# A change to a kernel

A Trainium2 kernel in Tile. Each change is traced through the code before it is run; then its result is given, and at the end why.

## The inputs

From the reference program:

~~~python
kernel_name = 'mk_gnn_preln_d1_gnn_r16_673c24'
~~~

The reference program's inputs, by name, type and shape:

~~~text
x: float32 [1024, 512]
src: int32 [16384]
dst: int32 [16384]
L0_gnn_cond: float32 [16, 256, 512]
L0_gnn_bn_w: float32 [512]
L0_gnn_bn_b: float32 [512]
L0_gnn_gcn_in_w: float32 [512, 512]
L0_gnn_gcn_in_b: float32 [512]
L0_gnn_gcn_out_w: float32 [512, 512]
L0_gnn_gcn_out_b: float32 [512]
L0_gnn_Wq: float32 [4, 512, 512]
L0_gnn_Wk: float32 [4, 512, 512]
L0_gnn_Wv: float32 [4, 512, 512]
L0_gnn_Wo: float32 [4, 512, 512]
L0_gnn_ln2_w: float32 [4, 512]
L0_gnn_ln2_b: float32 [4, 512]
L0_gnn_ln3_w: float32 [4, 512]
L0_gnn_ln3_b: float32 [4, 512]
L0_gnn_geglu_w: float32 [4, 512, 4096]
L0_gnn_geglu_b: float32 [4, 4096]
L0_gnn_ffo_w: float32 [4, 2048, 512]
L0_gnn_ffo_b: float32 [4, 512]
~~~

## The kernel

This version passes the check below. Parts that the changes do not touch are left out, as marked.

~~~python
from contextlib import ExitStack, contextmanager, nullcontext
import concourse.bass as bass
import concourse.tile as tile
from concourse import mybir
from concourse.masks import make_identity
from concourse._compat import with_exitstack
F32 = mybir.dt.float32
F16 = mybir.dt.float16
BF16 = mybir.dt.bfloat16
F32R = mybir.dt.float32r
I32 = mybir.dt.int32
AF = mybir.ActivationFunctionType
OP = mybir.AluOpType
AX = mybir.AxisListType
P = 128
EPS = 1e-5
RSQRT_SEED = float(0x5F3759DF)
TINY = 2.0 ** -12
# ... lines 19 to 46 left out
):
    nc = tc.nc
    N, D = x.shape
    E = src.shape[0]
    BS, M, DC = cond.shape
    L = Wq.shape[0]
    DFF = ffo_w.shape[1]
# ... lines 54 to 56 left out
    KC = D // P
    HP = H // 2
    ET = E // P
# ... lines 60 to 64 left out
    const = ctx.enter_context(tc.tile_pool(name="const", bufs=1))
# ... lines 66 to 68 left out
    rows = ctx.enter_context(tc.tile_pool(name="rows", bufs=1))
# ... lines 70 to 73 left out
    def waiting_for(ins, engine):
        traced = nc.cur_bb.bb.instructions
        n = len(traced)
        yield
        for i in traced[n:]:
            if i.engine == engine:
                tc.add_manual_dep(i, ins.ins.name, mybir.DependencyInfo(
                    mybir.DependencyClass.Sync, mybir.DependencyReason.DATA))
    def bank(name):
        return psum.tile([P, 512], F32, tag="bank", name=name)
    def t512(name, dtype=F32):
        return work.tile([P, 512], dtype, tag="t512", name=name)
# ... lines 86 to 136 left out
    def scaled(xts, mv, rstd, name, to=None):
# ... lines 138 to 157 left out
    gcols = const.tile([P, L * 2 * DFF // P], F32, name="gcols")
# ... lines 159 to 229 left out
    def multiply(to, left, right, cols_of, start, each=lambda ins: ins):
# ... lines 231 to 245 left out
    def begin(l, g, x, of, s1, behind=None):
# ... lines 247 to 255 left out
    gp = graph.enter_context(tc.tile_pool(name="graph", bufs=1))
# ... lines 257 to 297 left out
    high = gp.tile([ET, P], F32, name="high")
# ... lines 299 to 314 left out
    pc = bank("pc")
# ... lines 316 to 330 left out
    (_, load_act, load_pe, load_dve, _), (unsorted,) = nc.values_load_multi_w_load_instructions(total_out, min_val=0,
                                                                   max_val=2 * P)
# ... lines 333 to 380 left out
        for _ in project_steps(*args):
# ... lines 382 to 391 left out
    sums = slot("sums")
# ... lines 393 to 403 left out
        hot = gp.tile([P, P], BF16, tag="low", name=name, bufs=5)
# ... lines 405 to 410 left out
        nc.scalar.activation(off, off, AF.Relu, bias=1.0, scale=-1.0)
# ... lines 412 to 416 left out
    def count(t):
        if t % 8 == 0:
            lows.update(zip(range(t + 4, t + 8), low_hots(t + 4, 4)))
        low = lows.pop(t) if t in lows else low_hot(t, f"lo_{t}")
# ... lines 421 to 423 left out
        for j in touched(t):
            begun = j in acc
# ... lines 426 to 445 left out
    def count_any():
        pe = bank("edges_any")
        for i, of in enumerate((edges_f[:, 2, :], high)):
# ... lines 449 to 454 left out
        for quarter in range(4):
            of = [bank(f"ca_{quarter}_{s}") for s in range(4)]
            n0 = quarter * 2 * P
            for t in range(ET):
                low = low_hot(t, f"la_{quarter}_{t}")
# ... lines 460 to 509 left out
    begun = {"k0": begin(0, 0, "kT", of_k(blocks_of_w(raw_wk), conds[0, 0]), firsts[:, 0, :],
# ... lines 511 to 518 left out
        for _ in steps:
# ... lines 520 to 528 left out
    with waiting_for(rsqrt.first, mybir.EngineType.PE):
# ... lines 530 to 533 left out
    def aggregate(parts, name, emit):
        for ds in [(0, 1), *((d,) for d in range(2, NB))]:
            pa = [bank(f"agg_{name}_{d}") for d in ds]
            for s in range(NB):
                for d, to in zip(ds, pa):
                    for i, part in enumerate(parts):
# ... lines 540 to 544 left out
    def aggregate_turned(pa, counts, parts, sources, half, stop):
        for k in range(KC):
            for s in sources:
                for i, part in enumerate(parts):
# ... lines 549 to 553 left out
            yield k
    def add_left_turned(left, rows, pas):
        for d in range(NB):
            nc.sync.dma_start(left.rearrange("p a b -> p (a b)"), left_dram[d])
            c0 = d % 4 * P
            for k in range(KC):
# ... lines 560 to 565 left out
    parts_pool = graph.enter_context(tc.tile_pool(name="parts", bufs=NB))
    high_rows = [parts_pool.tile([P, 512], F32, tag="high", name=f"high_{nb}") for nb in range(NB)]
    parts_in = of_twelve_bits(high_rows), of_twelve_bits(rows_of("hs_low"))
    for nb in range(NB):
        own, hi = hs_in[nb], high_rows[nb]
        if nb == NB - 1:
            nc.scalar.mul(own, own, root[:, nb:nb + 1])
            nc.scalar.copy(parts_in[0][nb], own)
            last_low = nc.gpsimd.tensor_tensor(parts_in[1][nb], own, hi, OP.subtract)
        else:
            nc.scalar.mul(parts_in[0][nb], own, root[:, nb:nb + 1])
            nc.vector.scalar_tensor_tensor(parts_in[1][nb], own, root[:, nb:nb + 1], hi,
                                           OP.mult, OP.subtract)
    nc.gpsimd.tensor_copy(dinv, root)
    with tc.issue_after(last_low.ins):
        sum_cond(0, turned[0])
    def into_h(d, pa):
        nc.vector.scalar_tensor_tensor(h[d], pa, root[:, d:d + 1], h[d], OP.mult, OP.add)
    def acc_tile(name):
        return accs.tile([P, 512], F32, tag="acc", name=name)
    def norm(blocks, name):
        return dict(zip(blocks, normalised([h[nb] for nb in blocks], name)))
    def turn(xn, to_halves, c0, wcol, bcol, name, by=(0, 1)):
        pt = transposed(xn, name)
        for k in range(KC):
# ... lines 591 to 593 left out
            if by[k % 2]:
                nc.vector.tensor_scalar(to, of, w, b, OP.mult, OP.add)
            else:
                nc.scalar.activation(to, of, AF.Identity, bias=b, scale=w)
    def weight_sums(w, name):
        s = slots_of(2, name)
        blk = blocks_of_w(w)
        s1, s2, s4 = (halves_of(s[i // 2][:, i % 2, :]) for i in range(3))
        weight_sums.last = sums_of_a(nc.gpsimd, *blk, s1, s2, s4)
        weight_sums.spare = s[1][:, 1, :]
        return [blk[0], blk[1], s4, blk[3], s1, s2, blk[2]]
    def seven(name, product, c11, c12, c21, c22, s1=None, beside=lambda ins: None,
              late=lambda: None):
        b, c, d = (bank(f"{n}_{name}") for n in ("pb", "pc", "pd"))
        begun = s1 is not None
        if not begun:
            a = bank(f"pa_{name}")
            product(0, a, True)
            s1 = acc_tile(f"s1_{name}")
            nc.scalar.copy(s1, a)
        product(5, b, True)
        u2 = acc_tile(f"u2_{name}")
        nc.vector.tensor_tensor(u2, b, s1, OP.add)
        product(6, c, True)
        u3 = acc_tile(f"u3_{name}")
        nc.vector.tensor_tensor(u3, c, u2, OP.add)
        product(4, d, True)
        beside(nc.vector.tensor_tensor(c22, halves_of(d), halves_of(u3), OP.add))
        if not begun:
# ... lines 623 to 626 left out
        nc.vector.tensor_tensor(c21, halves_of(c), halves_of(u2), OP.add)
        product(2, d, False)
        return nc.vector.tensor_tensor(c12, halves_of(d), halves_of(u2), OP.add)
    def keys(l, g, wk, begun=None, *beside):
        kT, s1 = begun or (slots_of(2, f"kT_{l}_{g}"), None)
        return kT, seven(f"k_{l}_{g}", of_k(wk, conds[l, g]), *blocks_out(kT), s1, *beside)
    def values(l, g, wv, begun=None, **also):
        v, s1 = begun or (slots_of(2, f"v_{l}_{g}"), None)
# ... lines 635 to 641 left out
    def scores(l, g, qT, kT):
        c0 = (g % 4) * P
        probs = {}
        banks = [bank(f"sc_{l}_{g}_{u}") for u in range(4)]
        halves = (1, 0) if g and g % 2 == 0 else (0, 1)
        for c2 in halves:
            for a in range(2):
                for j in range(2):
                    pj = slice(j * DH, (j + 1) * DH)
                    for b in range(2):
                        with tc.issue_after(mix.last.ins) if g else nullcontext():
# ... lines 653 to 656 left out
        for u in (2 * c2 + j for c2 in halves for j in range(2)):
# ... lines 658 to 660 left out
            pr = t512(f"pr_{l}_{g}_{u}")
            pr3 = pr.rearrange("p (a m) -> p a m", a=2)
            tot = small.tile([P, 2], F32, tag="tot", name=f"tot_{l}_{g}_{u}")
            for a in range(2):
                nc.scalar.activation(pr3[:, a, :], ps3[:, a, :], AF.Exp,
                                     bias=nmax[:, a:a + 1], accum_out=tot[:, a:a + 1])
            inv = small.tile([P, 2], F32, tag="inv", name=f"inv_{l}_{g}_{u}")
            nc.vector.reciprocal(inv, tot)
            for a in range(2):
                scores.last = nc.vector.tensor_scalar(pr3[:, a, :], pr3[:, a, :], inv[:, a:a + 1],
                                                      None, OP.mult)
            probs[u] = pr
        return probs
    def mix(l, g, probs, v, between=lambda: None):
        oT = t512(f"oT_{l}_{g}")
        po = bank(f"po_{l}_{g}")
        def weigh(c2, pTs):
            for a in range(2):
                c = 2 * c2 + a
                for b in range(2):
                    for m in range(MB):
                        for j in range(2):
                            n0 = c * P + b * NPG
                            at = (a * MB + m) * P + b * NPG
                            mix.last = nc.tensor.matmul(
# ... lines 686 to 689 left out
        last = None
        for c2 in dict.fromkeys(u // 2 for u in probs):
            pTs = []
            for j in range(2):
                u = 2 * c2 + j
                pt = transposed(probs[u], f"pr_{l}_{g}_{u}")
                pT = t512(f"pT_{l}_{g}_{u}")
# ... lines 697 to 701 left out
            if last is not None:
                between()
                weigh(*last)
            last = (c2, pTs)
        weigh(*last)
        nc.vector.tensor_copy(oT, po)
        return oT
    def attn_out(l, g, oT, wo):
        pw = bank(f"pw_{l}_{g}")
# ... lines 711 to 714 left out
    def wo_sums(wo):
        b11, b12, b21, b22 = (wo[k][:, :, d * M:(d + 1) * M] for k in range(2) for d in range(2))
        sums = four_wide("wo_sums")
        t1, t2, t3, t4 = (halves_of(sums[:, i, :]) for i in range(4))
        for to, of, less in ((t1, b12, b11), (t3, b22, b12), (t2, b22, t1), (t4, b21, t2)):
            nc.gpsimd.tensor_tensor(to, of, less, OP.subtract)
        return [b11, b21, b22, t4, t1, t2, t3]
    def pair_sums(l, g, oTs):
# ... lines 723 to 725 left out
        s, more = acc_tile(f"os_{n}"), acc_tile(f"om_{n}")
        s1, s2, s4 = (halves_of(x) for x in (s[:, :M], s[:, M:], more[:, :M]))
        t.tensor_tensor(s1, a21, a22, OP.add)
        t.tensor_tensor(a21, a11, a21, OP.subtract)
        t.tensor_tensor(s2, s1, a11, OP.subtract)
        t.tensor_tensor(s4, a12, s2, OP.subtract)
        return [a11, a12, s4, a22, s1, s2, a21], more[:, M:], acc_tile(f"ou_{n}")
    def attn_out_pair(g, left, p1, kept, right, ab, cd, each=lambda ins: ins):
# ... lines 734 to 736 left out
        def product(i, to, start):
            multiply(to, left[i], right[i], [(0, P, 0, M)], start, each)
        u2, p7 = kept[:, :M], kept[:, M:]
# ... lines 740 to 743 left out
        yield
# ... lines 745 to 747 left out
        nc.vector.tensor_tensor(u2, b, p1, OP.add)
        t.tensor_tensor(p7, p7, u2, OP.add)
        t.tensor_tensor(h22, p7, h22, OP.add)
        yield
# ... lines 752 to 755 left out
        t.tensor_tensor(h21, u2, h21, OP.add)
        yield
        product(2, d, False)
        nc.vector.tensor_tensor(h12, d, h12, OP.add)
        t.tensor_tensor(h12, u2, h12, OP.add)
# ... lines 761 to 766 left out
        return load_w(ffo_w[l][r * D:(r + 1) * D, :], f"wff_{l}_{r}")
    def geglu_weights(l, r, wval, wgate):
        s = slots_of(3, f"ges_{l}_{r}")
        sums_of_a(nc.gpsimd, *wval, *wgate, *s)
        return order7([*wval, *wgate], *s)
    def out_weights(t, l, r, wff):
        s = slots_of(2, f"wffs_{l}_{r}")
        b11, b12, b21, b22 = (wff[k][:, :, d * M:(d + 1) * M] for k in range(2) for d in range(2))
        t1, t2, t4 = (halves_of(s[i // 2][:, i % 2, :]) for i in range(3))
        sums_of_b(t, b11, b12, b21, b22, t1, t2, t4)
        return [b11, b21, b22, t4, t1, t2, b12]
    class Quad:
        def __init__(self, l, r, c, left, right, f):
# ... lines 780 to 788 stand in the diff
            self.s1 = acc_tile(f"gs1_{self.n}")
            nc.scalar.copy(self.s1, self.a)
        def second(self):
            self.product(1, self.a, False)
# ... lines 793 to 821 stand in the diff
        sums_of_a(t, *blk, s1, s2, s4)
        return order7(blk, s1, s2, s4)
    def quarters(room):
        return [room[:, k, j * M:(j + 1) * M] for k in range(2) for j in range(2)]
    def inner_right(t, b11, b12, b21, b22, rooms):
        t1, t2, t3, t4 = rooms
        for to, of, less in ((t1, b12, b11), (t3, b22, b12), (t2, b22, t1), (t4, b21, t2)):
            t.tensor_tensor(to, of, less, OP.subtract)
        return [b11, b21, b22, t4, t1, t2, t3]
    INNER = (0, 5), (6, 4)
    def inner_lefts(left, rooms):
        return {i: inner_left(nc.gpsimd, left[i], *rooms[3 * n:3 * n + 3])
                for n, i in enumerate(INNER[0] + INNER[1])}
    def inner_right_of(i, right, rooms):
        return inner_right(nc.gpsimd, *quarters(right[i]), rooms)
    class InStep:
        def seven_of(self, two):
            a, b, c, d = (bank(f"{self.x}{y}_{self.n}_{two[0]}") for y in "abcd")
            w = self.w
            s1, u2 = self.sums(two)
            def product(k, to, start):
                for n, i in enumerate(two):
                    left, right = self.step(i, k)
                    tc.keep_in_program_order(
                        nc.tensor.matmul(to[:, n * M:(n + 1) * M], left, right,
                                         start=start and n == 0, stop=True, skip_group_check=True))
            def add(to, x, y):
                return nc.vector.tensor_tensor(to, halves_of(x), halves_of(y), OP.add)
# ... lines 850 to 852 left out
            add(halves_of(u2), b, s1)
            product(6, c, True)
            add(halves_of(s1), c, u2)
# ... lines 856 to 860 left out
            add(w[1][:, :, :M], c, u2)
            product(2, d, False)
            self.last = add(w[0][:, :, M:], d, u2)
            return (a, b, c, d), [[x[:, n, :] for x in w] for n in range(2)]
        def sums(self, two):
            return [acc_tile(f"{self.x}{y}_{self.n}_{two[0]}") for y in "su"]
        def run(self, meanwhile=lambda: None, beside=lambda *banks: iter(())):
# ... lines 868 to 874 left out
            others = beside(x, y)
            for q in (1, 0):
                self.product(1, 1 - q, a[1 - q])
                nc.vector.tensor_tensor(w5[q], c[q], w5[q], OP.add)
                nc.scalar.copy(d[q], w5[q])
                self.first(1 - q, a[1 - q])
                self.upper(q, d[q], w7[q])
                next(others, None)
            with tc.issue_after(self.last.ins):
                meanwhile()
            for q in range(2):
                self.product(3, q, c[q])
                self.lower(q, c[q], w7[q], a[q])
                next(others, None)
            for q in range(2):
# ... lines 890 to 907 stand in the diff
        pin(nc.gpsimd.tensor_tensor(s.bitcast(F32R), h, l, OP.subtract))
    def columns_of(t):
        return t.rearrange("p (b k c) -> p b k c", k=2, c=P)
    def flat(t):
        return t.rearrange("p a b -> p (a b)")
    class Chunk:
        def __init__(self, l, r, c):
            self.n, self.c = f"{l}_{r}_{c}", c
            self.cv = l * 2 * DFF // P + r * KC + c
            self.x = [flat(slot(f"gxa_{self.n}")), t512(f"gxb_{self.n}")]
            if c % 2 == 0:
                tag = ("row", "last")[c // 2]
                Chunk.room = rows.tile([P, D], F32, tag=tag, name=f"gy_{self.n}")
            self.last = columns_of(Chunk.room)[:, c % 2]
            for k, n in enumerate((2, 1)):
# ... lines 923 to 927 left out
            self.parts = [None, None]
        def sums(self):
            a, b = (columns_of(x) for x in self.x)
            for to, x, y, op in ((a[:, 3], a[:, 2], b[:, 1], OP.add),
                                 (a[:, 2], a[:, 0], a[:, 2], OP.subtract),
                                 (a[:, 1], a[:, 3], a[:, 0], OP.subtract),
                                 (self.last, b[:, 0], a[:, 1], OP.subtract)):
                pin(nc.gpsimd.tensor_tensor(to, x, y, op))
        def split(self, low):
            if low:
                to = [t512(f"g{n}b_{self.n}") for n in "hls"]
            else:
                to = [flat(slot(f"g{n}a_{self.n}")) for n in "hls"]
            split_left(self.x[low], *to)
            self.parts[low] = [columns_of(t.bitcast(F32R)) for t in to]
        def part(self, i, which):
            n = SPLIT.index(i)
            return self.parts[n // 4][which][:, n % 4]
        def multiply(self, i, which, to, start, stop):
            for k in range(2):
                pin(nc.tensor.matmul(to, self.part(i, which)[:, k, :],
                                     self.rights[i][which].bitcast(F32R)[:, k, :],
                                     start=start and k == 0, stop=stop and k == 1,
                                     skip_group_check=True))
        def begin(self, i):
            to = self.banks[i] = bank(f"g{i}_{self.n}")
# ... lines 954 to 956 left out
        def scale(self, i):
            to = self.begin(i)
            pin(nc.scalar.mul(to, to, 1.0 + TINY))
        def scale_onto(self, i, term):
            to = self.begin(i)
            pin(nc.vector.scalar_tensor_tensor(to, to, 1.0 + TINY, term, OP.mult, OP.add))
# ... lines 963 to 966 left out
        def gate(self, to, of):
            cg = self.cv + DFF // P
            pin(nc.scalar.activation(to, of, AF.Gelu, bias=gcols[:, cg:cg + 1]))
        def steps(self, sum_next, split_low):
            n, bias = self.n, gcols[:, self.cv:self.cv + 1]
            def add(to, x, y):
                pin(nc.vector.tensor_tensor(to, x, y, OP.add))
# ... lines 974 to 976 left out
            yield
            s1, u2, u3 = (acc_tile(f"g{x}_{n}") for x in ("s1", "u2", "u3"))
            pin(nc.scalar.copy(s1, self.end(0)))
            self.scale(6)
            yield
            add(u2, self.end(5), s1)
            yield
            sum_next()
            self.scale(4)
            add(u3, self.end(6), u2)
            self.scale_onto(1, s1)
            g1 = acc_tile(f"g1_{n}")
            d = self.end(4)
            add(g1, d, u3)
            self.gate(g1, g1)
            self.scale_onto(3, u3)
            split_low()
            yield
            a = self.end(1)
            yield
            g0 = acc_tile(f"g0_{n}")
            self.gate(g0, self.end(3))
            for k in range(2):
                pin(nc.tensor.matmul(d, self.last[:, k, :], self.rights[2][:, k, :], start=False,
                                     stop=k == 1, skip_group_check=True))
            f0, f1 = self.f.of(self.c)
            pin(nc.vector.scalar_tensor_tensor(f0, a, bias, g0, OP.add, OP.mult))
            add(d, d, u2)
            yield
            pin(nc.vector.scalar_tensor_tensor(f1, d, bias, g1, OP.add, OP.mult))
    class KeyPair(InStep):
        x = "k"
        def __init__(self, l, g, wk, lefts, rights, right):
            self.n, self.left, self.right = f"{l}_{g}", wk, right
            self.inner = lefts, rights
            self.w = slots_of(2, f"kw_{l}_{g}")
            self.kT = slots_of(4, f"kT_{l}_{g}")
            self.su = [acc_tile(f"k{y}_{self.n}") for y in "su"]
        def sums(self, two):
            return self.su
        def step(self, i, k):
            lefts, rights = self.inner
            return lefts[i][k], rights[i][k]
        def product(self, i, q, to):
            for k in range(2):
                for n, right in enumerate(self.right):
                    tc.keep_in_program_order(
                        nc.tensor.matmul(to[:, n * M:(n + 1) * M],
                                         self.left[i][:, k, q * P:(q + 1) * P],
                                         right[i][:, k, :], start=False, stop=k == 1,
                                         skip_group_check=True))
        def to(self, d, q, b):
            return self.kT[2 * d + q][:, :, b * M:(b + 1) * M]
        def of(self, n):
            return lambda c2, a: self.kT[2 * c2 + a][:, n, :]
# ... lines 1032 to 1041 left out
        of = conds[l, g], conds[l, g + 1]
        return {i: inner_right(nc.gpsimd, *(x[i][:, k, :] for k in range(2) for x in of), quarters(room))
                for i, room in zip(INNER[0] + INNER[1], rooms)}
    class Gated:
        def __init__(self, l, r):
            self.n, self.tiles, self.s = f"{l}_{r}", [], None
        def of(self, c):
            if c == len(self.tiles):
                self.tiles.append(slot(f"fT_{self.n}_{c}"))
            return [self.tiles[c][:, i, :] for i in range(2)]
        def sums(self, c, t=nc.vector, each=lambda ins: ins):
            if c < 2:
                a11, a21 = self.of(c)
                each(t.tensor_tensor(a21, a11, a21, OP.subtract))
                return
            if c == 2:
                self.s = slots_of(3, f"fs_{self.n}")
            (a11, a21), (a12, a22) = self.of(c - 2), self.of(c)
            s1, s2, s4 = (x[:, c % 2, :] for x in self.s)
            each(t.tensor_tensor(s2, a22, a21, OP.subtract))
            each(t.tensor_tensor(s1, s2, a11, OP.add))
            Gated.last = each(t.tensor_tensor(s4, a12, s2, OP.subtract))
        def left(self):
            blocks = [[self.of(2 * j + k)[i] for k in range(2)] for i in range(2) for j in range(2)]
            return order7(blocks, *([x[:, k, :] for k in range(2)] for x in self.s))
# ... lines 1067 to 1077 stand in the diff
        a, b, c, d = (bank(f"{x}_{n}") for x in ("fa", "fb", "fc", "fd"))
        h11, h12, h21, h22 = (hall[:, 4 * i + 2 * s:4 * i + 2 * s + 2, j * M:(j + 1) * M]
                              for i in range(2) for j in range(2))
        def product(i, to, start):
            for q in range(2):
                for k in range(2):
                    each(nc.tensor.matmul(to[:, q * M:(q + 1) * M],
                                          left[i][k][:, (2 * s + q) * P:(2 * s + q + 1) * P],
                                          right[i][:, k, :], start=start and q == 0 and k == 0,
                                          stop=q == 1 and k == 1, skip_group_check=True))
        def add(to, of):
            each(nc.vector.tensor_tensor(to, halves_of(of), to, OP.add))
        product(0, a, True)
        if r:
            each(nc.vector.tensor_tensor(u, a, u, OP.add))
# ... lines 1093 to 1099 left out
        each(nc.vector.tensor_tensor(u, b, u, OP.add))
# ... lines 1101 to 1111 left out
    class QueryQuad:
# ... lines 1113 to 1115 left out
        def product(self, i, to, start):
            multiply(to, self.left[i], self.right[i],
                     [(self.c * P, (self.c + 1) * P, 0, 512)], start)
        def first(self):
            self.a = bank(f"qa_{self.n}")
            self.product(0, self.a, True)
            self.s1 = acc_tile(f"qs1_{self.n}")
# ... lines 1123 to 1126 left out
        def rest(self):
            def add(to, of, term):
                nc.vector.tensor_tensor(to, of, term, OP.add)
            b, c, d = (bank(f"{x}_{self.n}") for x in ("qb", "qc", "qd"))
            u2, u3 = (acc_tile(f"{x}_{self.n}") for x in ("qu2", "qu3"))
            self.product(5, b, True)
            add(u2, b, self.s1)
            self.product(6, c, True)
            add(u3, c, u2)
            self.product(4, d, True)
            add(self.to[1][1], d, u3)
            self.product(3, c, False)
            add(self.to[1][0], c, u2)
            self.product(2, d, False)
            add(self.to[0][1], d, u2)
    class QueryPair(InStep):
# ... lines 1143 to 1148 left out
        def step(self, i, k):
            lefts, rights = self.inner
            return lefts[i][k], rights[i][k]
        def product(self, i, q, to):
            multiply(to, self.left[i], self.right[i], [(q * P, (q + 1) * P, 0, 512)], False,
                     tc.keep_in_program_order)
# ... lines 1155 to 1162 left out
    def queries(l, wq, lefts=None, summed=None):
        qT = [slots_of(2, f"qT_{l}_{i}") for i in range(2)]
        right = [lnT[0][0], lnT[0][1], lnT[1][1], lnS[2], lnS[0], lnS[1], lnT[1][0]]
        if lefts:
            rooms = [t512(f"qr_{l}_{i}") for i in range(8)]
            with waiting_for(summed, mybir.EngineType.Pool):
                rights = {i: inner_right_of(i, right, [x[:, j * M:(j + 1) * M]
                                                       for x in rooms[2 * n:2 * n + 2]
                                                       for j in range(2)])
                          for n, i in enumerate(INNER[0] + INNER[1])}
            QueryPair(l, wq, right, (lefts, rights), qT).run()
        else:
            quads = [QueryQuad(l, c, wq, right, qT) for c in range(2)]
            for q in quads:
                q.first()
            for q in quads:
                q.second()
            for q in quads:
                q.rest()
# ... lines 1182 to 1184 left out
        of = [lnT[i][k][:, :, c0:c0 + P] for k in range(2) for i in range(2)]
# ... lines 1186 to 1194 left out
    def scale_first(half, root):
# ... lines 1196 to 1198 left out
        scale_first.last = scaled.last
    def ready_first(l, blocks):
        xns.update(norm(blocks, f"ln2_{l}_{blocks[0]}"))
    def turn_first(l, blocks):
        for nb in blocks:
            xn, c0 = xns.pop(nb), nb % 4 * P
            turn(xn, lnT[nb // 4], c0, LN2W + l * KC, LN2B + l * KC, f"ln2_{l}_{nb}")
    nc.vector.tensor_scalar(cols[:, :2 * L * KC], cols[:, :2 * L * KC], DH ** -0.5, None, OP.mult)
# ... lines 1207 to 1216 left out
    def load_projections(l):
# ... lines 1218 to 1224 left out
        with waiting_for(Gated.last, mybir.EngineType.Pool):
            wq = weight_sums(wq, f"wqs_{l}")
        return wk, wv, (wq, weight_sums.spare), wo, ffb, spare
    def load_last():
        w = load_w(gcn_out_w, "w_out")
        pairs = slots_of(NB // 2, "base")
        for i, pair in enumerate(pairs):
            nc.sync.dma_start(pair, base_dram[2 * i:2 * i + 2].rearrange("n p d -> p n d"))
        again = [t.bitcast(F32R).rearrange("p a b -> p (a b)") for t in slots_of(NB, "ce")]
        for to, of in zip(again, c_dram):
            nc.gpsimd.dma_start(to, of.rearrange("p d n -> p (d n)"))
        nc.sync.dma_start(dinv_dram.rearrange("n p -> p n"), dinv)
        row = [t512(f"dinv_{half}") for half in range(2)]
# ... lines 1238 to 1244 left out
    with waiting_for(scale_first.last, mybir.EngineType.Pool):
# ... lines 1246 to 1249 left out
    with tc.issue_after(load_w.last.ins):
        for d in range(NB):
            nc.sync.dma_start(c_dram[:, :, d, :].rearrange("s p n -> p s n"), by_sources(C[d]))
    for l in range(L):
        wk, wv, wq, wo, ffb, spare = projections
        if l:
            lnS = slots_of(3, f"ln2S_{l}")
            kv_next = kv(l, 0, wk, wv, lambda _: ready_first(l, left_to_turn[2:]))
            with waiting_for(scaled.last, mybir.EngineType.Pool):
# ... lines 1259 to 1261 left out
                rooms.extend(t512(f"ql_{l}_{i}") for i in range(2))
# ... lines 1263 to 1270 left out
        else:
            lnS = slots_of(3, f"ln2S_{l}")
            roots = []
            def root_beside(ins):
                with tc.issue_after(ins.ins):
                    roots.append(deviations(mv_first[1], "ln2_0_4"))
            kT, last_key = keys(0, 0, wk, begun["k0"], root_beside)
            with tc.issue_after(last_key.ins):
                scale_first(1, *roots)
            turn_first(0, [0, 1, 2, 3])
            with waiting_for(scale_first.last, mybir.EngineType.Pool):
                wq = weight_sums(wq, "wqs_0")
            kv_next = kT, values(0, 0, wv, begun["v0"])
# ... lines 1284 to 1286 left out
            kT_1, last_key = keys(0, 1, wk, begun["k1"])
            with tc.issue_after(last_key.ins):
# ... lines 1289 to 1292 left out
            with tc.issue_after(summed.ins):
# ... lines 1294 to 1300 left out
        def ln3_norm(*blocks, behind=None):
            with tc.issue_after(behind.ins) if behind else nullcontext():
# ... lines 1303 to 1306 left out
        def ln3_turn(nb, by=(0, 1)):
            turn(xns.pop(nb), ln3T[nb // 4], nb % 4 * P, LN3W + l * KC, LN3B + l * KC,
# ... lines 1309 to 1315 left out
        if l == 0:
            nc.vector.tensor_tensor(x_shift, x_mean.rearrange(
                "p a (b c) -> p (a b) c", c=2)[:, :, 0], x_root, OP.mult)
            nc.vector.tensor_scalar(x_shift, x_shift, -1.0, None, OP.mult)
        fetched = {}
        def fetch_x(nb):
            fetched[nb] = acc_tile(f"x_again_{nb}"), acc_tile(f"bias_out_{nb}")
            nc.sync.dma_start(fetched[nb][0], x[nb * P:(nb + 1) * P, :])
            load_row(gcn_out_b, 0, "bias_out", fetched[nb][1])
        def base_of(nb):
            (xt, bias_out), xn = fetched.pop(nb), acc_tile(f"again_{nb}")
            nc.scalar.activation(xn, xt, AF.Relu, bias=x_shift[:, nb:nb + 1],
# ... lines 1328 to 1332 left out
        def scale_kept():
            root = deviations(mv_kept, f"ln3_{l}_0")
            less = small.tile([P, 4], F32, tag="less", name=f"less_{l}", bufs=1)
            nc.vector.scalar_tensor_tensor(
                less, mv_kept.rearrange("p (n c) -> p n c", c=2)[:, :, 0], -1.0, root,
                OP.mult, OP.mult)
            for nb in range(4):
                xns[nb] = t512(f"xn_ln3_{l}_{nb}")
                nc.scalar.activation(xns[nb], h[nb], AF.Identity, bias=less[:, nb:nb + 1],
# ... lines 1342 to 1345 left out
        for g in range(NG - 1):
# ... lines 1347 to 1358 left out
            if turn_two:
                with waiting_for(scores.last, mybir.EngineType.Pool):
# ... lines 1361 to 1363 left out
            if g % 2:
                with waiting_for(scores.last, mybir.EngineType.Pool):
                    key_rights = cond_rights(l, g + 1)
                def kept_moments(ins):
                    if g > 1:
                        with tc.issue_after(ins.ins):
                            moments_into(mv_kept[:, 2 * (g - 3):2 * (g - 1)], [h[g - 3], h[g - 2]],
                                         f"ln3_{l}_{g - 3}")
                vs[g + 1] = values(l, g + 1, wv, beside=kept_moments)
            elif g:
                turned = range(g) if g == NG - 2 else []
                if turned:
                    with waiting_for(scores.last, mybir.EngineType.Pool):
                        left = geglu_weights(l, 0, *raw)
                vs[g + 1] = values(l, g + 1, wv, late=lambda: [ln3_turn(nb) for nb in turned])
            else:
                kT, vs[1] = kT_1, values(l, 1, wv)
                kTs[1] = whole(kT)
                if l:
                    with waiting_for(scores.last, mybir.EngineType.Pool):
                        wo7 = wo_sums(wo)
            if not g:
                spare.append(rows.tile([P, D], F32, tag="last", name=f"spare_{l}"))
# ... lines 1387 to 1400 left out
            if g % 2:
# ... lines 1402 to 1406 left out
                pair.run(scale_kept if g == NG - 3 else lambda: None,
                         lambda *banks: attn_out_pair(g - 1, *blocks, wo7, *banks,
                                                      tc.keep_in_program_order))
# ... lines 1410 to 1415 left out
        f, quads = quads_of(l, 0, left, right)
        probs = scores(l, g, qT, kT)
        attn_out(l, g - 1, oT, wo)
        quads[0].first()
        quads[1].first()
        oT = mix(l, g, probs, v, quads[2].first)
# ... lines 1422 to 1424 left out
        quads[3].first()
        quads[0].second()
        ln3_turn(g - 1, (0, 0))
        ln3_sums(nc.vector, g - 1)
        quads[1].second()
        ln3_turn(g, (1, 1))
        summed = ln3_sums(nc.vector, g)
        with tc.issue_after(summed.ins):
            for nb in range(NB):
                add_bias(nb)
        quads[2].second()
        quads[3].second()
        last = l == L - 1
        lnT = None
        kept = [t512(f"kept_{l}_{i}") for i in range(2)]
        raw_out = load_out(l, 0)
        more = [slot(f"gr_{l}_{i}") for i in range(2 * len(SPLIT) - 2)]
        wide = four_wide(f"gr_{l}")
        more.extend(wide[:, 2 * i:2 * i + 2, :] for i in range(2))
        begun = {i: (right[i], *more[2 * n:2 * n + 2]) for n, i in enumerate(SPLIT)}
# ... lines 1445 to 1459 stand in the diff
            if chunks:
                ready.append(Chunk(l, *chunks.pop(0)))
        def sum_chunk(n):
            if n < len(ready):
                ready[n].sums()
        def split(n, low):
            if n < len(ready):
# ... lines 1467 to 1479 stand in the diff
        raw_out = load_out(l, 1)
        def split_next(n):
            split(n, False)
            load()
        before = None
        for r in range(1, R):
            for c in range(KC):
                chunk = ready.pop(0)
                flow = chunk.steps(lambda: sum_chunk(1), lambda: split(0, True))
                chunk.f = f if c else Gated(l, r)
# ... lines 1490 to 1501 stand in the diff
                if r > 1 and c < 2:
                    split_next(1)
                    ffn_out(l, r - 1, c, kept_f.left(), wff, kept, pin)
                    if c == 1:
                        raw_out = load_out(l, r)
                if c == (KC - 1 if r + 1 < R else KC - 2):
                    wff = out_weights(nc.gpsimd, l, r, raw_out)
        for _ in range(3):
            next(before, None)
        f.sums(KC - 1, nc.vector, pin)
        fT = f.left()
        if last:
            w_out, base, again, dinv_row = load_last()
            with waiting_for(Gated.last, mybir.EngineType.Pool):
                w_out = out_weights(nc.gpsimd, L, 0, w_out)
            ffn_out(l, R - 1, 0, fT, wff, kept)
        else:
            lnT = [slots_of(2, f"ln2T_{l + 1}_{i}") for i in range(2)]
            projections = load_projections(l + 1)
            ffn_out(l, R - 1, 0, fT, wff, kept)
            ready_first(l + 1, [0, 1, 4, 5])
            ffn_out(l, R - 1, 1, fT, wff, kept)
# ... lines 1524 to 1528 left out
    def into_parts(nb):
        nc.scalar.mul(parts_out[0][nb], h[nb], dinv[:, nb:nb + 1])
        nc.vector.scalar_tensor_tensor(parts_out[1][nb], h[nb], dinv[:, nb:nb + 1],
                                       hs_out[0][nb], OP.mult, OP.subtract)
    for nb in (0, 1, 4, 5):
        into_parts(nb)
    ffn_out(L - 1, R - 1, 1, fT, wff, kept)
# ... lines 1536 to 1538 left out
    for half in range(2):
        pas.append([bank(f"agg_out_{half}_{k}") for k in range(KC)])
        for _ in aggregate_turned(pas[half], again, parts_out, (0, 1, 4, 5), half, False):
            pass
# ... lines 1543 to 1546 left out
    s1, s2, s3, s4 = slots_of(4, "as")
    def scale(half, k):
        nc.vector.tensor_tensor(aT[half][k // 2][:, k % 2, :], pas[half][k], dinv_row[half], OP.mult)
# ... lines 1550 to 1553 left out
    for k in aggregate_turned(pas[1], again, parts_out, (6, 7, 2, 3), 1, True):
        scale(1, k)
        sum_up(*((s3, a11, a21, OP.subtract) if k < 2 else (s1, a21, a22, OP.add)), k % 2)
    for sums in (s2, s1, a11), (s4, a12, s2):
        for i in range(2):
            sum_up(*sums, OP.subtract, i)
    class Rows:
        def __init__(self, p):
            self.p, self.at = p, slice(p * P, (p + 1) * P)
            self.x = bank(f"px_{p}")
            self.base = base[p], base[p + 4]
            self.w = acc_tile(f"pw_{p}")
        def product(self, i, to, start):
            left = (a11, a12, s4, a22, s1, s2, s3)[i]
            multiply(to, left[:, :, self.at], w_out[i], [(0, P, 0, M)], start)
        def add(self, row, at, of, engine=nc.vector):
            at = self.base[row][:, at]
            engine.tensor_tensor(at, of, at, OP.add)
# ... lines 1572 to 1579 left out
        def shared(self):
            self.y = bank(f"py_{self.p}")
            self.product(5, self.y[:, M:], True)
            u2 = self.w[:, M:]
            nc.vector.tensor_tensor(u2, self.y[:, M:], self.w[:, :M], OP.add)
            for row, j in ((1, 1), (1, 0), (0, 1)):
                self.add(row, slice(j * M, (j + 1) * M), u2, nc.gpsimd)
# ... lines 1587 to 1605 left out
    for two in every[:2], every[2:]:
        for step in Rows.shared, Rows.third, Rows.fourth, Rows.lower, Rows.upper:
            for x in two:
                step(x)
# ... lines 1610 to 1616 left out
def kernel(**inputs):
# ... lines 1618 to 1620 left out
    from concourse import mybir as _mybir
    from concourse.bass_utils import run_bass_kernel_spmd as _run
# ... lines 1623 to 1640 left out
~~~

## The check

Each version is built for the chip and then run in the instruction-level simulator with its race detector on. The run must end, and the outputs must be finite and agree with the reference within bounds. A version can fail by a data race, a semaphore race, a deadlock, NaN or inf, wrong values, a read of memory that it has not written, or a refusal by the build. The simulator fills memory that was never written with NaN and refuses most reads of bytes that still belong to an earlier tile. Tile gives a tile its slot at its first write; tiles of one tag take their slots in the order in which the code first writes them, while other ready work may be reordered; a deadlock over slots is found when the kernel is built.

## Change 1, to the kernel above

~~~diff
--- before.py
+++ after.py
@@ -780,9 +780,9 @@
             self.n, self.c, self.f = f"{l}_{r}_{c}", c, f
             self.cv = l * 2 * DFF // P + r * KC + c
             self.left, self.right = left, right
-        def product(self, i, to, start):
+        def product(self, i, to, start, each=lambda ins: ins):
             multiply(to, self.left[i], self.right[i],
-                     [(self.c * P, (self.c + 1) * P, 0, 512)], start)
+                     [(self.c * P, (self.c + 1) * P, 0, 512)], start, each)
         def first(self):
             self.a = bank(f"ga_{self.n}")
             self.product(0, self.a, True)
@@ -793,29 +793,33 @@
         def gate(self, pre, name):
             cg = self.cv + DFF // P
             nc.scalar.activation(pre, pre, AF.Gelu, bias=gcols[:, cg:cg + 1])
-        def rest(self):
-            n, c, bias = self.n, self.c, gcols[:, self.cv:self.cv + 1]
-            pb, pc, pd = (bank(f"{x}_{n}") for x in ("gb", "gc", "gd"))
-            self.product(5, pb, True)
-            u2 = acc_tile(f"gu2_{n}")
-            nc.vector.tensor_tensor(u2, pb, self.s1, OP.add)
-            self.product(6, pc, True)
-            u3 = acc_tile(f"gu3_{n}")
-            nc.vector.tensor_tensor(u3, pc, u2, OP.add)
-            self.product(4, pd, True)
-            g1 = t512(f"g1_{n}")
-            nc.vector.tensor_tensor(g1, pd, u3, OP.add)
+        def rest(self, fill):
+            n, bias = self.n, gcols[:, self.cv:self.cv + 1]
+            b, c, d = (bank(f"{x}_{n}") for x in ("gb", "gc", "gd"))
+            u2, u3 = (acc_tile(f"g{x}_{n}") for x in ("u2", "u3"))
+            g0, g1 = (t512(f"{x}_{n}") for x in ("g0", "g1"))
+            f0, f1 = self.f.of(self.c)
+            def add(to, x, y):
+                self.last = pin(nc.vector.tensor_tensor(to, x, y, OP.add))
+            self.product(5, b, True, pin)
+            add(u2, b, self.s1)
+            fill()
+            self.product(6, c, True, pin)
+            add(u3, c, u2)
+            fill()
+            self.product(4, d, True, pin)
+            add(g1, d, u3)
             self.gate(g1, n)
-            self.product(3, pc, False)
-            g0 = t512(f"g0_{n}")
-            nc.vector.tensor_tensor(g0, pc, u2, OP.add)
+            fill()
+            self.product(3, c, False, pin)
+            add(g0, c, u2)
             self.gate(g0, n)
-            self.product(2, pd, False)
-            v1 = acc_tile(f"gv1_{n}")
-            nc.vector.scalar_tensor_tensor(v1, pd, bias, u2, OP.add, OP.add)
-            f0, f1 = self.f.of(c)
-            nc.vector.tensor_tensor(f1, v1, g1, OP.mult)
-            return lambda: nc.vector.scalar_tensor_tensor(f0, self.a, bias, g0, OP.add, OP.mult)
+            fill()
+            self.product(2, d, False, pin)
+            add(d, d, u2)
+            pin(nc.vector.scalar_tensor_tensor(f0, self.a, bias, g0, OP.add, OP.mult))
+            pin(nc.vector.scalar_tensor_tensor(f1, d, bias, g1, OP.add, OP.mult))
+            fill()
     def inner_left(t, x, s1, s2, s4):
         n = x.shape[-1] // 2
         blk = [x[:, k, m * n:(m + 1) * n] for m in range(2) for k in range(2)]
@@ -890,18 +894,21 @@
                 self.product(2, q, d[q])
                 self.final(q, d[q])
     SPLIT = (0, 5, 6, 4, 1, 3)
+    pin = tc.keep_in_program_order
     def begin_right(name, x, h, s):
         nc.scalar.mul(h.bitcast(F32R), x, INWARD / TINY)
         for k in range(2):
             more = t512(f"{name}_{k}")
             nc.scalar.mul(more, h[:, k, :], 1.0 + TINY)
-            nc.vector.scalar_tensor_tensor(s.bitcast(F32R)[:, k, :], x[:, k, :], 1.0 / TINY, more,
-                                           OP.mult, OP.subtract)
-    def finish_right(name, x, h, s):
+            yield
+            pin(nc.vector.scalar_tensor_tensor(s.bitcast(F32R)[:, k, :], x[:, k, :], 1.0 / TINY,
+                                               more, OP.mult, OP.subtract))
+    def finish_right(name, x, h):
         low = slot(name)
-        nc.vector.scalar_tensor_tensor(low.bitcast(F32R), x, 1.0 / TINY, h, OP.mult, OP.subtract)
-        return h, low, s
-    pin = tc.keep_in_program_order
+        for k in range(2):
+            yield low
+            pin(nc.vector.scalar_tensor_tensor(low.bitcast(F32R)[:, k, :], x[:, k, :], 1.0 / TINY,
+                                               h[:, k, :], OP.mult, OP.subtract))
     def split_left(x, h, l, s):
         pin(nc.scalar.mul(h.bitcast(F32R), x, INWARD * TINY))
         pin(nc.vector.scalar_tensor_tensor(l.bitcast(F32R), h, -1.0 / TINY, x, OP.mult, OP.add))
@@ -1067,11 +1074,6 @@
     def quads_of(l, r, left, right):
         f = Gated(l, r)
         return f, [Quad(l, r, c, left, right, f) for c in range(KC)]
-    def geglu(quads, f, beside):
-        for c, q in enumerate(quads):
-            q.last = q.rest()()
-            beside(c)
-            f.sums(c)
     def ffn_out(l, r, s, left, right, kept, each=lambda ins: ins):
         n = f"{l}_{r}_{s}"
         u = kept[s]
@@ -1445,15 +1447,29 @@
         Chunk.rights = {2: right[2]}
         def finish_rights(*of):
             for i in of:
-                Chunk.rights[i] = finish_right(f"gl_{l}_{i}", *begun[i])
-        def parts_beside(c):
-            with tc.issue_after(quads[c].last.ins):
-                for i in SPLIT[2 * c:2 * c + 2]:
-                    begin_right(f"gt_{l}_{i}", *begun[i])
-                if c == 2:
-                    finish_rights(0, 1)
-        wff = out_weights(nc.gpsimd, l, 0, raw_out)
-        geglu(quads, f, parts_beside)
+                x, high, mid = begun[i]
+                flow = finish_right(f"gl_{l}_{i}", x, high)
+                Chunk.rights[i] = high, next(flow), mid
+                yield
+                for _ in flow:
+                    yield
+        def all_parts():
+            for i in SPLIT:
+                yield from begin_right(f"gt_{l}_{i}", *begun[i])
+                if i == 5:
+                    yield from finish_rights(0, 1)
+        parts = all_parts()
+        next(parts)
+        def fill():
+            next(parts, None)
+        for c, q in enumerate(quads):
+            q.rest(fill)
+            if c == 0:
+                with waiting_for(q.last, mybir.EngineType.Pool):
+                    wff = out_weights(nc.gpsimd, l, 0, raw_out)
+            f.sums(c, nc.gpsimd if c < 3 else nc.vector, pin)
+        for _ in parts:
+            pass
         chunks = [(r, c) for r in range(1, R) for c in range(KC)]
         ready = []
         def load():
@@ -1467,13 +1483,15 @@
                 ready[n].split(low)
         load()
         sum_chunk(0)
-        finish_rights(5, 6)
+        for _ in finish_rights(5, 6):
+            pass
         ffn_out(l, 0, 0, f.left(), wff, kept, pin)
         split(0, False)
         split(0, True)
         load()
         sum_chunk(1)
-        finish_rights(4, 3)
+        for _ in finish_rights(4, 3):
+            pass
         ffn_out(l, 0, 1, f.left(), wff, kept, pin)
         split(1, False)
         load()
@@ -1490,12 +1508,14 @@
                 next(flow)
                 if c > 2 or r == 1 and c or r > 1 and c == 0:
                     split_next(0)
-                for _ in range(3):
+                for step in range(3):
                     if before:
                         next(before, None)
+                        if step == 2 and c == 0:
+                            f.sums(KC - 1, nc.vector, pin)
                     next(flow)
-                if before:
-                    f.sums((c - 1) % KC, nc.vector, pin)
+                if c:
+                    f.sums(c - 1, nc.vector, pin)
                 before = flow
                 if c == 0:
                     kept_f, f = f, chunk.f
~~~

### Trace

1. Hunks in order.
- `Quad.product` gains `each`, passed on to `multiply`.
- `Quad.rest(fill)` replaces `rest()`. It uses banks gb/gc/gd and acc tiles gu2/gu3, with gv1 gone. It also uses t512 tiles g0/g1 and the `self.f.of(c)` slots, with five `fill()` calls per quad.
- `pin` moves up. `begin_right` becomes a generator with one yield per k and t512 tile `more`. `finish_right` becomes a generator over one `slot`.
- `geglu` is removed.
- The layer body gains `finish_rights` as a generator, `all_parts`, `fill`, a quad loop, `out_weights` behind quad 0, and `f.sums` on Pool for c<3.
- `finish_rights(5, 6)` and `(4, 3)` are drained by loops.
- In the chunk loop, `f.sums(KC - 1)` moves inside step 2 at c == 0, and the others are guarded by `if c`.

2. Does `pin` exist when `rest` runs? It is a closure name assigned after `SPLIT`, and `rest` is called only in the layer loop, so it does. Does `pin` return the instruction? `Gated.last = each(...)` is passed to `waiting_for`, which reads `ins.ins.name`, and `each` is `pin` there in the passing version. So `self.last` is usable.

3. Banks in `rest`. Four `self.a` banks are held from `first()`, and b, c, d make seven. The old code held the same set. The first writes come as 5→b, 6→c, 4→d. Products 3 into c and 2 into d use start False, and they come after u3 and g1 have read c and d. They must accumulate on the tensor values left by 6 and 4.
The VectorE reads between do not alter PSUM, and the PSUM page says VectorE does not change `has_written`. Closed by `self.product(3, c, False, pin)` adding to untouched bank data.

4. Arithmetic of the tail. Old v1 = d + bias + u2 and f1 = v1*g1. New `add(d, d, u2)` comes after the last product into d, then `(d + bias) * g1`. The result is the same. Operand rules: `add(d, d, u2)` has one PSUM and one SBUF tensor input and an F32 output to PSUM. f0 takes `self.a` (PSUM) and g0 (SBUF). Each has a single PSUM input, which the PSUM page allows. In `f.sums`, GpSimd gets only `f.of` and `self.s`, all slots in SBUF.

5. The generator `begin_right`. The first `next(parts)`, before any quad, issues the h mul for i=0 and the `more` mul for k=0. The next resume issues the subtract of k=0 and the `more` mul of k=1. The next issues the subtract of k=1, then goes on to the following i. Each `more` therefore lives across one fill. For i itself, h is written before `more` reads `h[:, k, :]`. Nothing is wrong inside this generator.

6. The generator `finish_right`. `next(flow)` allocates `low` and yields it before any instruction. `Chunk.rights[i]` is set to (high, low, mid), the same order as the old `h, low, s`. The for loop resumes: subtract for k=0, yield, subtract for k=1, stop. Both halves are written and the tuple is right.

7. What does `finish_right` read, and has it been written? It reads x and `h[:, k, :]`. `begun` maps i to `(right[i], *more[2 * n:2 * n + 2])` with n its position in `SPLIT = (0, 5, 6, 4, 1, 3)`:
- i=0: more[0], more[1]
- i=5: more[2], more[3]
- i=6: more[4], more[5]
- i=4: more[6], more[7]
- i=1: more[8], more[9]
- i=3: the two views of `wide`

The old code ran `finish_rights(0, 1)` at c == 2, after `SPLIT[4:6]` = (1, 3) had been begun by the loop above it.

8. Running `all_parts` by hand.
- start: i=0, h and more k=0, stop.
- fill 1: i=0 subtract k=0, more k=1.
- fill 2: i=0 subtract k=1; i=5, h, more k=0.
- fill 3: i=5 subtract k=0, more k=1.
- fill 4: i=5 subtract k=1, then `if i == 5` holds, so `finish_rights(0, 1)` starts: i=0, low allocated, yield.
- fill 5 (end of quad 0): low_0 k=0.
- fill 6 (quad 1): low_0 k=1; then i=1, `x, high, mid = begun[1]`, low_1 allocated, yield.
- fill 7: `tensor` subtract into low_1[:, 0] with in1 = high[:, 0] = more[8][:, 0].
- fill 8: the same for k=1; then the outer loop goes on to i=6.

`begin_right` for i=1, whose `nc.scalar.mul(h.bitcast(F32R), x, INWARD / TINY)` is the only printed write of more[8], runs only after i=6 and i=4.

9. Could another line have written more[8] earlier? It is made by `slot(f"gr_{l}_{i}")` just before `begun`. The diff's contiguous lines after it hold no write of `more` except through `begin_right`. Could the scheduler move the later mul ahead? Dependencies follow traced order, so the later mul is a write after the read, not its source. So the VectorE subtract reads a tile with no prior write in program order. Its bytes are either unassigned, since the slot is given at first write, or another tile's. This is certain for layer 0 on every schedule. Whether the builder or the simulator speaks first is not shown.

10. Remaining places. `wff = out_weights(...)` sits inside `waiting_for(q.last, Pool)`. `q.last` is quad 0's `add(d, d, u2)`, an earlier instruction, and `wff` is set before `ffn_out`. `f.sums(c, gpsimd)` follows quad c's f0/f1 in code, so the data dependency covers it. c=3 uses vector, and `f.left()` comes after it.

11. Chunk loop. `steps` has six yields among its visible lines. Four resumes run under its own turn and three under the next, and the third writes f1. At c == 0 with `before` set, `f.sums(3)` comes after that third resume, and f is still the previous round's, since `kept_f, f = f, chunk.f` comes later. For c ≥ 1, `f.sums(c - 1)` comes after all three. At r=1, c=0, `before` is None. Consistent.

12. Slot supply. gl_0 and gl_1 are now first written earlier relative to fs, fT and wffs. The `slot` buffer count is left out, so no total can be formed, and a slot deadlock is possible but not shown.

13. Weighing. Product, banks, tail arithmetic, generators and chunk sums all close. The one certain fault is `if i == 5: yield from finish_rights(0, 1)`, which consumes right 1's high part before it is begun. The forecast is a read of a tile not yet written. A build refusal or NaN on the same read is the less likely form of it, and a slot deadlock is only possible.

Verdict before the run: it reads memory that it has not written, or goes out of bounds (chance of passing: 4 in 100).

### Result

The version read memory that it had not written, or went out of bounds.

~~~text
RuntimeError: Attempt to read data for sbuf tensor gr_0_8_17918 (id: 5448) accessed memory that's potentially conflicting with
  - kT_0_6_3_17215 (line 87, id: 5308)
~~~

## Trying a fix

Steps 8 and 9 found this fault: gr_0_8_17918 is `more[8]` of layer 0, whose slot bytes still belong to kT_0_6_3_17215. The test `i == 5` starts the finishing; a repair needs right 1 begun first, and `i == 1` is the earliest such place.

~~~diff
--- before.py
+++ after.py
@@ -1457,5 +1457,5 @@
             for i in SPLIT:
                 yield from begin_right(f"gt_{l}_{i}", *begun[i])
-                if i == 5:
+                if i == 1:
                     yield from finish_rights(0, 1)
         parts = all_parts()
~~~

Both halves of `high` for right 0 and right 1 are now written before `finish_right` reads them. Sixteen yields still fit in the first resume and twenty fills, and gl_0 and gl_1 are first written during quad 2, before fs, as in the passing version. They now precede fT_2, a small reordering of slots. The t512 tiles `more` beside g0 and g1, and the Pool sums, remain as less likely second faults. Chance of passing: 84 in 100.

The patched version passed the check.

The pass confirms that starting `finish_rights(0, 1)` after right 1 is begun removes the refused read, and that no second fault showed in the check; the patched version was not run on a chip. The patch cures the fault and keeps the interleaved fills. It gives up only the early finishing of rights 0 and 1, which now starts at fill 10. The change's other hunks were not tested alone.

## Why change 1 failed

The deciding rule comes from the code and the message: a tile must be written, in code order, before an instruction like this subtract reads it, since the dependency that Tile draws for a read cannot point at a write traced later. The message names the tile and no instruction, but the VectorE subtract of `finish_right` is the only printed read of more[8] traced before its first write, and the patch that moved it behind that write passed. Before the change, `finish_rights(0, 1)` stood at `c == 2`, after the loop over `SPLIT[4:6]`.

A chip would be harmed: the low part of right 1 would be x/TINY less stale data, while the later products use the true high part. This follows from the code; not run on a chip.

The trace in hindsight. The forecast before the run was right. Steps 7 to 9 decided it: the place of right 1 in `begun`, the hand-run fills and the missing earlier write. Recounted, these numbers hold, as do the six yields and seven resumes of step 11.

Step 9 left open whether the builder or the simulator would speak; the message shows a refused read of data. Step 12 is wrong in two points: gl_0 and gl_1 came before fs already, and of the two only gl_0 moved ahead of wffs, while gl_1, first written at fill 7, still comes after wffs, which is first written after quad 0. Its possible deadlock rested on the left-out `slot` buffer count. The failing version reached a read error, so no slot deadlock stopped its build, and the patched version passed.

To carry over. When straight-line stages become generators that interleave, list the order in which each item's begin and finish are resumed, and check that every finish comes after the begin of the same item, not just of the item that triggers it.
